# A change to a kernel

A Trainium2 kernel in raw Bass. Each change is traced through the code before it is run; then its result is given, and at the end why.

## The inputs

From the reference program:

~~~python
kernel_name = 'mk_flamingo_gated_d1_seqx_r4_c4e83a'
~~~

The reference program's inputs, by name, type and shape:

~~~text
x: float32 [8, 512, 256]
ctx_1024: float32 [8, 512, 256]
g_xattn: float32 [1]
g_ffn: float32 [1]
L0_xattn_Wq: float32 [256, 256]
L0_xattn_Wk: float32 [256, 256]
L0_xattn_Wv: float32 [256, 256]
L0_xattn_Wo: float32 [256, 256]
L0_ffn_Wg: float32 [256, 8]
L0_ffn_bg: float32 [8]
L0_ffn_W1: float32 [8, 256, 256]
L0_ffn_b1: float32 [8, 256]
L0_ffn_W2: float32 [8, 256, 256]
L0_ffn_b2: float32 [8, 256]
~~~

## The kernel

This version passes the check below. Parts that the changes do not touch are left out, as marked.

~~~python
from contextlib import ExitStack
import concourse.bass as bass
from concourse import mybir
ALU = mybir.AluOpType
ACT = mybir.ActivationFunctionType
AX = mybir.AxisListType
F32 = mybir.dt.float32
BF16 = mybir.dt.bfloat16
I32 = mybir.dt.int32
U32 = mybir.dt.uint32
P = 128
D = 256
KC = D // P
H = 16
EPS = 1e-5
T8 = 8
E = 8
DE = D + E
RING = 8
OUT = 8
EARLY = 2 * RING
SPREAD = 16 * T8
WARM = 7
LATE = 16 * (E // 2) * 3
W1 = KC * D + KC
W1_RING = 4
CAPPED = "an expert in the table is a count of at most E entries, capped at E - 1 where the table is made"
AHEAD = 3
YL_ORDER = (0, 2, 1)
TAB_TURNS = (EARLY // W1_RING - 2, 6)
MEAN, RSTD, TOK = D + E, D + E + 1, D + E + 2
ROW = D + E + 4
C_ID, C_TRI, C_REV, C_BASE, C_TRI8 = 0, P, 2 * P, 2 * P + 8, 2 * P + 16
C_TOK = C_TRI8 + 64
C_NUM = C_TOK + 32
C_BLK = C_NUM + E * 32
C_END = C_BLK + 2
def wait(eng, sem, value):
    if isinstance(value, int) and value <= 0:
        return
    eng.wait_ge(sem, value)
def wait_apart(eng, sem, value, passed):
    if isinstance(value, int) and value <= 0:
        return
    eng.wait_ge(sem, value)
    eng.sem_inc(passed, 1)
class Steps:
    def __init__(self, eng, sem, call, per_call):
        self.eng, self.sem, self.base, self.per, self.at = eng, sem, call * per_call, per_call, 0
    def then(self, ins, passed=None):
        ins.then_inc(self.sem, 1)
        self.at += 1
        assert self.at <= self.per
        if passed is None:
            self.eng.wait_ge(self.sem, self.base + self.at)
        else:
            wait_apart(self.eng, self.sem, self.base + self.at, passed)
def flamingo_block(nc, x, x_t, ctx_t, g_x, g_f, w_kv, w_qg, w_o, wo_t, bg, w1b, w2, b2, consts, out):
    tokens = x.shape[0]
    tiles = tokens // P
    pairs = tiles // 2
    region = P + tokens
    blocks = tiles + E - 1
    last_pair = pairs - 1
    last_batch = pairs // 2 - 1
# ... lines 66 to 68 left out
    rows = nc.dram_tensor("routed_rows", (E * region, ROW), F32).ap()
    with ExitStack() as stack:
        def sb(name, shape, dt=F32):
            return stack.enter_context(nc.sbuf_tensor("sb_" + name, shape, dt))
        def ps(name, shape):
            return stack.enter_context(nc.psum_tensor("ps_" + name, shape, F32))
        def sem(name):
            return stack.enter_context(nc.semaphore(name))
# ... lines 77 to 161 left out
        to = ps("to", [P, 512])
# ... lines 163 to 168 left out
        lap_ps = qo[:, 960:992]
        def rows_of(j):
            return xs[j // 2][:, 2 * (j % 2):2 * (j % 2) + 2, :]
        def row_numbers(m):
            first = 4 if isinstance(m, int) and m == last_batch else 0
            return pos_i[:, first:first + 4]
        def rank_ps(m, first, end):
            bank = av if isinstance(m, int) and m == last_batch - 1 else qo[:, 448:512]
            return bank[:, first:end]
        cst_in, gate_in, late_in = sem("cst_in"), sem("gate_in"), sem("late_in")
        first_in = sem("first_in")
# ... lines 180 to 190 left out
        passed_dve, passed_pool = sem("passed_dve"), sem("passed_pool")
        ln_step, ln_var, ln_pow, qn_done = sem("ln_step"), sem("ln_var"), sem("ln_pow"), sem("qn_done")
        q_done, kv_done, k0_done = sem("q_done"), sem("kv_done"), sem("k0_done")
        yq_out, yk_out, yv_out = sem("yq_out"), sem("yk_out"), sem("yv_out")
        score_done = sem("score_done")
        max_done, sub_done, exp_done = sem("max_done"), sem("sub_done"), sem("exp_done")
        at_done, at_out = sem("at_done"), sem("at_out")
        sum_done, inv_done, rt_done = sem("sum_done"), sem("inv_done"), sem("rt_done")
        av_done = sem("av_done")
        om_done = sem("om_done")
        cn_done, ot_done, ot_out, wo_done = sem("cn_done"), sem("ot_done"), sem("ot_out"), sem("wo_done")
        res_step, res_var, res_pow = sem("res_step"), sem("res_var"), sem("res_pow")
        pick_step, oh_done, rank_done = sem("pick_step"), sem("oh_done"), sem("rank_done")
        pos_step, rank_read, pos_done = sem("pos_step"), sem("rank_read"), sem("pos_done")
        routed = sem("routed")
        pad_in = sem("pad_in")
        tab_step, tab_done, turned = sem("tab_step"), sem("tab_done"), sem("turned")
        left_done, taken_step, lap_step = sem("left_done"), sem("taken_step"), sem("lap_step")
        lap_done, lap_spread = sem("lap_done"), sem("lap_spread")
        xb_in = [sem(f"xb_in{i}") for i in range(RING)]
        w1_done = sem("w1_done")
        xbn_done, xbt_done, xbt_out = sem("xbn_done"), sem("xbt_done"), sem("xbt_out")
        h_done, gelu_done = sem("h_done"), sem("gelu_done")
        y_done, yb_done, yf_done, yl_done = sem("y_done"), sem("yb_done"), sem("yf_done"), sem("yl_done")
        stored = [sem(f"stored{i}") for i in range(OUT)]
        ident = cst[:, C_ID:C_ID + P]
        block = stack.enter_context(nc.Block(no_gpsimd_drain=True))
        def slots(eng, pre, slot, end=None, first=2, last=2, step=2):
            pre()
            for k in range(first):
                slot(k, k % step, k // 2)
            with eng.Fori(0, (pairs - first - last) // step) as turn:
                for k in range(first, first + step):
                    slot(step * turn + k, k % step, step // 2 * turn + k // 2)
            for k in range(pairs - last, pairs - 2 if end else pairs):
                slot(k, k % step, k // 2)
            if end:
                end()
        def has(k, shift):
            return not isinstance(k, int) or 0 <= k + shift < pairs
        def block_slots(eng, slot, skew, first=EARLY):
            with eng.Fori(first // RING, blocks // RING) as turn:
                for q in range(RING):
                    slot(RING * turn + q, q, turn)
            for b in range(blocks - blocks % RING, blocks + skew):
                slot(b, b % RING, b // RING)
        def divide(eng, n):
            eng.wait_ge(om_done, n + 1)
            eng.wait_ge(rt_done, n + 1)
            wait(eng, ot_done, n)
            eng.tensor_tensor(cn[:].rearrange("p u h i -> p h u i"), om[:].rearrange("p h (u i) -> p h u i", u=2),
                              rt[:].rearrange("p (u i) -> p u i", u=2).unsqueeze(1).broadcast_to([P, H, 2, H]),
                              ALU.mult).then_inc(cn_done, 1)
        def landed(sems, q, t, ahead, count):
            return sems[(q + ahead) % 2], count * (t + (q + ahead) // 2 + 1)
        def load_x(eng, n, i, count):
            wait(eng, x_in[i], count)
            eng.dma_start(x_sb[:, bass.ds(2 * n, 2), 0:D], x_v[:, bass.ds(2 * n, 2), :]).then_inc(x_in[i], 16)
        def load_ct(eng, n, i):
            wait(eng, kv_done, n - 1 if not isinstance(n, int) or n > 1 else 0)
            eng.dma_start(ct[i][:].rearrange("p a b c -> p (a b c)"),
                          ctx_t[bass.ds(n, 1)].rearrange("a p f -> p (a f)")).then_inc(ct_in[i], 16)
        def load_xt(eng, n, i):
            wait(eng, q_done, n - 1 if not isinstance(n, int) or n > 1 else 0)
            eng.dma_start(xt[i][:].rearrange("p a b c -> p (a b c)"),
                          x_t[bass.ds(n, 1)].rearrange("a p f -> p (a f)")).then_inc(xt_in[i], 16)
        def spread_k(eng, n, i, blocks_of):
            eng.wait_ge(yk_out, n + 1)
            for t in blocks_of:
                eng.dma_start(kb[i][H * t:H * t + H, t, :], y_k[i][H * t:H * t + H, :]).then_inc(kb_in[i], 16)
        def spread_v(eng, n, i, blocks_of):
            wait(eng, av_done, n - 1 if not isinstance(n, int) or n > 1 else 0)
            eng.wait_ge(yv_out, n + 1)
            for t in blocks_of:
# ... lines 265 to 267 left out
        def _(sp):
            def late_w2(e):
                sp.dma_start(w2_sb[:, bass.ds(e, 2)], w2[:, bass.ds(e, 2)]).then_inc(late_in, 16)
            def late_w1(e):
                sp.dma_start(w1_all[:, bass.ds(e, 2), :], w1b.rearrange("e p f -> p e f")[:, bass.ds(e, 2)]).then_inc(late_in, 16)
# ... lines 273 to 292 left out
            def slot(k, q):
                spread_k(sp, k + 2, q, range(T8))
                spread_v(sp, k + 2, q, range(T8))
# ... lines 296 to 299 left out
            with sp.Fori(1, E // 2 + 1) as turn:
                late_w2(2 * turn - 2)
                slot(2 * turn, 0)
                late_b2(2 * turn - 2)
                slot(2 * turn + 1, 1)
            for k in range(E + 2, pairs - 2):
                late_w1(2 * (k - E - 2))
                spread_k(sp, k + 2, k % 2, range(T8))
                spread_v(sp, k + 2, k % 2, range(0, T8, 2) if k + 2 == last_pair else range(T8))
            def fetch(b, q, turn):
                row = sp.value_load(tab[0:1, 0, bass.ds(b, 1)], min_val=0, max_val=(E - 1) * region + tokens)
                wait(sp, yf_done, b - RING + 1)
                sp.dma_start(xb[q], rows[bass.ds(row, P), :]).then_inc(xb_in[q], 16)
            sp.wait_ge(tab_done, TAB_TURNS[0])
            sp.wait_ge(routed, 32 * (last_pair - 3))
            for b in range(EARLY):
                fetch(b, b % RING, b // RING)
            sp.wait_ge(tab_done, sum(TAB_TURNS))
            sp.wait_ge(routed, 32 * pairs)
            sp.wait_ge(pad_in, 16 * E // 2)
            block_slots(sp, fetch, 0)
            for i in range(OUT):
                sp.wait_ge(stored[i], 16 * ((blocks + OUT - 1 - i) // OUT))
        @block.tensor
        def _(pe):
            def project_kv(n, i, s):
                for kc in range(KC):
                    last = pe.matmul(pr[:, s * 512:(s + 1) * 512], lhsT=ct[i][:, kc, s, :], rhs=wkv[:, :, kc, :],
                                     start=(kc == 0), stop=(kc == KC - 1))
                if s == 1:
                    last.then_inc(kv_done, 1)
            def project_first_k():
                for kc in range(KC):
                    if kc == 0:
                        pe.wait_ge(first_in, 32)
                    else:
                        pe.wait_ge(ct_in[0], 16)
                        pe.wait_ge(wkv_in[0], 16)
# ... lines 338 to 341 left out
            def project_first_v(s):
# ... lines 343 to 345 left out
                if s == 1:
                    last.then_inc(kv_done, 1)
            def project_264(src, w, dst, done, halves=(0, 1)):
                for s in halves:
                    for kc in range(KC):
                        last = pe.matmul(dst[:, s * 512:s * 512 + DE], lhsT=src[:, kc, s, :], rhs=w[:, kc, :],
                                         start=(kc == 0), stop=(kc == KC - 1))
                if 1 in halves:
                    last.then_inc(done, 1)
            def project_q(n, i):
                wait(pe, qn_done, n)
                wait(pe, res_step, 3 * (n - 3) + 1 if not isinstance(n, int) or n > 2 else 0)
                project_264(xt[i], wqg_c, qo, q_done)
            def project_q_last():
                pe.wait_ge(xt_in[1], 16 * (pairs // 2))
                pe.wait_ge(yk_out, pairs)
                pe.wait_ge(yv_out, pairs)
                project_264(xt[1], wqg_c, pr, q_done)
            def scores(n, i):
# ... lines 365 to 413 left out
            def project_o_14(s):
                if s == 0:
                    pe.wait_ge(ot_out, last_pair)
                    pe.wait_ge(qn_done, pairs)
                project_264(ot_14, wog, pr, wo_done, (s,))
            def project_o_15(s):
                if s == 0:
                    pe.wait_ge(ot_out, pairs)
                    pe.wait_ge(res_step, 3 * (last_pair - 2) + 1)
                project_264(ot, wog, qo, wo_done, (s,))
            def ranks(m):
                pe.wait_ge(oh_done, m + 1)
                if isinstance(m, int) and m == last_batch - 1:
                    pe.wait_ge(om_done, pairs)
                pe.matmul(rank_ps(m, 0, 5 * E), lhsT=tri[:], rhs=oh_b[:].rearrange("p s e -> p (s e)"), start=True, stop=False)
                for s in range(4):
                    last = pe.matmul(rank_ps(m, (s + 1) * E, 5 * E), lhsT=ones[:],
                                     rhs=oh_b[:, s].unsqueeze(1).broadcast_to([P, 4 - s, E]), start=False, stop=(s == 3))
                last.then_inc(rank_done, 1)
            def slot(k, q, t):
                pe.wait_ge(*landed(kb_in, q, t, 0, SPREAD))
                scores(k, q)
                if has(k, 2):
                    pe.wait_ge(*landed(ct_in, q, t, 2, 16))
                    pe.wait_ge(yk_out, k + 2)
                    pe.wait_ge(yv_out, k + 2)
                    project_kv(k + 2, q, 0)
                if has(k, -1):
                    transpose_o(k - 1)
                if has(k, 1):
                    pe.wait_ge(*landed(xt_in, q, t, 1, 16))
                    project_q(k + 1, 1 - q)
                transpose_a(k)
                if has(k, 2):
                    project_kv(k + 2, q, 1)
                if has(k, -1):
                    project_o(k - 1)
                if q == 1 and has(k, -3):
                    ranks(t - 1)
                if isinstance(k, int) and k == 0:
                    wo_gates()
                pe.wait_ge(*landed(vb_in, q, t, 0, SPREAD))
                values(k, q)
# ... lines 457 to 463 left out
            def warm():
                pe.wait_ge(const_step, 1)
                for _ in range(WARM):
                    pe.matmul(av[:, 0:P], lhsT=mean_w[:], rhs=mean_w[:], start=True, stop=True)
            def pre():
                warm()
                project_first_k()
                pe.wait_ge(wq_in, 16)
                for kc in range(KC):
                    last = pe.matmul(qo[:, 0:DE], lhsT=mean_w[:], rhs=wqg[:, kc, :], start=(kc == 0), stop=(kc == KC - 1))
                last.then_inc(mean_done, 1)
                pe.wait_ge(wkv_in[1], 16)
                project_first_v(0)
                pe.wait_ge(wqg_ok, 1)
                pe.wait_ge(xt_in[0], 16)
                project_q(0, 0)
                project_first_v(1)
                pe.wait_ge(ct_in[1], 16)
                pe.wait_ge(yk_out, 1)
                project_kv(1, 1, 0)
                pe.wait_ge(yv_out, 1)
                project_kv(1, 1, 1)
                pe.wait_ge(cst_in, 16)
                pe.wait_ge(zero_ok, 1)
            def end():
                n = last_pair - 1
                pe.wait_ge(kb_in[0], SPREAD * (pairs // 2))
                scores(n, 0)
                project_q_last()
                transpose_o(n - 1)
                transpose_a(n)
                project_o_13(0)
                pe.wait_ge(vb_in[0], SPREAD * (pairs // 2))
                values(n, 0)
                pe.wait_ge(kb_in[1], SPREAD * (pairs // 2))
                scores(n + 1, 1)
                transpose_o(n)
                project_o_13(1)
                project_o_14(0)
                transpose_a(n + 1)
                project_o_14(1)
                pe.wait_ge(vb_in[1], SPREAD * (pairs // 2))
                values(n + 1, 1)
                pe.wait_ge(late_in, LATE)
                pe.wait_ge(tab_done, TAB_TURNS[0])
                transpose_b(0, 0)
                transpose_b(1, 1)
                layer1(0, 0, 0)
                transpose_o(n + 1)
                layer1(1, 1, 0)
                transpose_b(2, 0)
                project_o_15(0)
                ranks(last_batch - 1)
                project_o_15(1)
                layer2(0, 0)
                transpose_b(3, 1)
            def transpose_b(b, i):
                pe.wait_ge(xbn_done, b + 1)
                wait(pe, xbt_out, b - 1)
                if isinstance(b, int) and b == 0:
                    pe.wait_ge(res_step, 3 * (last_pair - 1) + 1)
                for kc in range(KC):
                    last = pe.transpose(x_t_ps[i][:, kc * P:(kc + 1) * P], xbn[i][:, kc * P:(kc + 1) * P], ident)
                last.then_inc(xbt_done, 1)
            def layer1(b, q, turn):
                i = q % 2
                pe.wait_ge(xbt_out, b + 1)
                pe.wait_ge(w1_done, b + 1)
                wait(pe, gelu_done, b - 1)
                for ic in range(KC):
                    for kc in range(KC):
                        last = pe.matmul(h_ps[i][:, ic * P:(ic + 1) * P],
                                         lhsT=w1_sb[q % W1_RING][:, kc * D + ic * P:kc * D + (ic + 1) * P],
                                         rhs=xbt[i][:, kc, :], start=(kc == 0), stop=(kc == KC - 1))
                last.then_inc(h_done, 1)
            def layer2(b, i):
                ex = pe.value_load(tab[0:1, 1, bass.ds(b, 1)], min_val=0, max_val=E - 1)
                pe.wait_ge(gelu_done, b + 1)
                if isinstance(b, int) and b > blocks - AHEAD + 1:
                    pe.wait_ge(yf_done, b - 1)
                else:
                    wait(pe, yb_done, b - 1)
                if isinstance(b, int) and b == 0:
                    pe.wait_ge(rank_read, 2 * last_batch)
                if isinstance(b, int) and b == 1:
                    pe.wait_ge(ot_out, pairs)
                parts = y_last if isinstance(b, int) and b == blocks - 1 else [(y_ps[i], 0, D)]
                for dst, first, end in parts:
                    for ic in range(KC):
                        last = pe.matmul(dst, lhsT=ht[i][:, ic, :],
                                         rhs=w2_sb[:, bass.ds(ex, 1), ic, first:end].rearrange("p a d -> p (a d)"),
                                         start=(ic == 0), stop=(ic == KC - 1))
                    last.then_inc(y_done, 1)
            def expert_slot(b, q, turn):
                i = q % 2
                known = isinstance(b, int)
                if not known or b < blocks:
                    layer1(b, q, turn)
                if not known or b > 0:
                    layer2(b - 1, 1 - i)
                if not known or b + 2 < blocks:
                    transpose_b(b + 2, i)
            slots(pe, pre, slot, end)
            for b in range(2, EARLY):
                if b == 5:
                    layer1(5, 5, 0)
                    layer2(4, 0)
                    pe.wait_ge(res_step, 3 * last_pair + 1)
                    ranks(last_batch)
                    transpose_b(7, 1)
                else:
                    expert_slot(b, b % RING, b // RING)
                if b == RING + 6:
                    pe.wait_ge(lap_done, 1)
                    pe.matmul(lap_ps, lhsT=ones[:], rhs=lap_d[:], start=True, stop=True).then_inc(lap_spread, 1)
            block_slots(pe, expert_slot, 1)
        @block.scalar
        def _(act):
            def scale_q(n, src=qo):
                act.wait_ge(q_done, n + 1)
                act.wait_ge(ln_pow, n + 1)
                wait(act, yq_out, n)
                act.copy(x_sb[:, bass.ds(2 * n, 2), D:DE], src[:].rearrange("p (s c) -> p s c", s=2)[:, :, D:DE])
                for s in range(2):
                    last = act.activation(q_n[:, s, :], src[:, 512 * s:512 * s + D], ACT.Copy, scale=rstd[:, s:s + 1])
                last.then_inc(qn_done, 1)
            def exps(n):
                act.wait_ge(sub_done, n + 1)
                act.activation(pe_x[:], pe_x[:], ACT.Exp, scale=float(H) ** -0.5).then_inc(exp_done, 1)
# ... lines 593 to 596 left out
            def copy_ot(n, dst=ot):
                act.wait_ge(ot_done, n + 1)
                if dst is ot:
                    wait(act, wo_done, n if not isinstance(n, int) or n < last_pair else n - 1)
                act.copy(dst[:].rearrange("p k s (c t) -> p k (s c) t", c=4),
                         to[:].rearrange("p (k t b) -> p k b t", k=KC, b=T8)).then_inc(ot_out, 1)
            def slot(k, q, t):
                if has(k, 3):
                    load_ct(act, k + 3, 1 - q)
                if has(k, 2):
                    load_x(act, k + 2, q, 16 * (t + 1))
                    load_xt(act, k + 2, q)
                exps(k)
                if has(k, -1):
                    copy_ot(k - 1)
                if has(k, 1):
                    scale_q(k + 1)
                copy_at(k)
            def pre():
                act.dma_start(wkv[:, 0, 0, :], w_kv[0][:, 0, :]).then_inc(first_in, 16)
                act.dma_start(wkv[:, 0, 1, :], w_kv[0][:, 1, :]).then_inc(wkv_in[0], 16)
                act.dma_start(wkv[:, 1], w_kv[1]).then_inc(wkv_in[1], 16)
                load_x(act, 0, 0, 0)
                act.wait_ge(const_step, 1)
                act.activation(gelu_0[:], mean_w[:, 0:2], ACT.Exp)
                load_x(act, 1, 1, 0)
                act.dma_start(wo_sb, w_o).then_inc(wo_in, 16)
                act.dma_start(wog[:, :, 0:D], wo_t).then_inc(wo_in, 16)
                act.dma_start(gates[:, 0:1], g_x.partition_broadcast(P)).then_inc(gate_in, 16)
                act.dma_start(gates[:, 1:2], g_f.partition_broadcast(P)).then_inc(gate_in, 16)
                act.dma_start(bg_sb[:], bg.partition_broadcast(P)).then_inc(gate_in, 16)
                act.wait_ge(zero_ok, 1)
                act.wait_ge(kb_clear[0], 1)
                spread_k(act, 0, 0, range(4))
                scale_q(0)
                load_ct(act, 2, 0)
                act.wait_ge(vb_clear[0], 1)
                spread_v(act, 0, 0, range(1, T8, 2))
                act.wait_ge(gate_in, 48)
                act.activation(tg[:], gates[:], ACT.Tanh).then_inc(tanh_ok, 1)
            def expert_slot(b, q, turn):
                i = q % 2
                known = isinstance(b, int)
                if not known or b < blocks:
                    gelu(b, q)
                if not known or b + 2 < blocks:
                    copy_xbt(b + 2, i)
                if not known and q == 1:
                    act.wait_ge(tab_done, turn + 1)
                if not known or b + 3 < blocks:
                    copy_w1(b + 3, q + 3)
# ... lines 648 to 663 left out
            def end():
                n = last_pair - 1
                exps(n)
                copy_ot(n - 1)
                copy_at(n)
                scale_q(n + 1, pr)
                spread_v(act, n + 1, 1, range(1, T8, 2))
                copy_ot(n, ot_14)
                exps(n + 1)
                copy_at(n + 1)
                act.activation(gelu_0[:], tg[:], ACT.Gelu)
                act.wait_ge(tab_done, TAB_TURNS[0])
                act.wait_ge(late_in, LATE)
                copy_w1(0, 0)
                copy_xbt(0, 0)
                copy_xbt(1, 1)
                copy_w1(1, 1)
                gelu(0, 0)
                copy_ot(n + 1)
                copy_xbt(2, 0)
                copy_w1(2, 2)
# ... lines 685 to 695 left out
        def _(dve):
# ... lines 697 to 712 left out
            def turn_v(n, i):
                dve.transpose(y_v[i][:].rearrange("p (t h) -> p h t", h=H),
                              pr[:].rearrange("p (s v h j) -> p v h s j", s=2, v=2, h=H)[:, 1]).then_inc(yv_out, 1)
# ... lines 716 to 728 left out
            def scores_of():
                return so[:].rearrange("p (t j) -> p t j", j=H)
            def largest(n):
                dve.wait_ge(score_done, n + 1)
                dve.tensor_reduce(mx[:], scores_of(), AX.X, ALU.max).then_inc(max_done, 1)
# ... lines 734 to 738 left out
            def sums(n):
                dve.wait_ge(exp_done, n + 1)
                dve.tensor_reduce(sm[:], pe_x[:].rearrange("p (t j) -> p t j", j=H), AX.X, ALU.add).then_inc(sum_done, 1)
# ... lines 742 to 746 left out
            def turn_inverse(n):
                dve.wait_ge(inv_done, n + 1)
                wait(dve, cn_done, n)
                dve.transpose(rt[:], rs[:]).then_inc(rt_done, 1)
# ... lines 751 to 754 left out
            def residual(n, j, src=qo):
                if isinstance(n, int) and n == last_pair - 1:
                    dve.wait_ge(routed, 32 * (n - 2))
                else:
                    wait(dve, routed, 32 * (n - 3) if not isinstance(n, int) or n > 3 else 0)
                if isinstance(n, int) and n == 0:
                    dve.wait_ge(tanh_ok, 1)
                dve.wait_ge(wo_done, n + 1)
                dve.scalar_tensor_tensor(rows_of(j)[:, :, 0:DE], src[:].rearrange("p (s c) -> p s c", s=2)[:, :, 0:DE],
                                         tg[:, 0:1], x_sb[:, bass.ds(2 * n, 2), :], ALU.mult, ALU.add).then_inc(res_step, 1)
            def stats_1(n, j):
                dve.wait_ge(res_step, 3 * n + 1)
                for s in range(2):
                    last = dve.bn_stats(st1[:, s, :], rows_of(j)[:, s, 0:D])
                last.then_inc(res_step, 1)
            def stats_2(n, j):
                wait_apart(dve, res_step, 3 * n + 2, passed_dve)
                for s in range(2):
                    last = dve.bn_aggr(rows_of(j)[:, s, MEAN:RSTD + 1], st1[:, s, :])
                last.then_inc(res_step, 1)
            def wide(ap):
                return ap.unsqueeze(1).broadcast_to([P, 4, E])
            def deep(ap):
                return ap.unsqueeze(2).broadcast_to([P, 4, E])
# ... lines 779 to 782 left out
            def pick_2(m):
                dve.wait_ge(pick_step, 6 * m + 1)
                dve.tensor_tensor(lg[:], lg[:], wide(bg_sb[:]), ALU.add).then_inc(pick_step, 1)
            def pick_3(m):
                dve.wait_ge(pick_step, 6 * m + 2)
                dve.tensor_reduce(lm[:], lg[:], AX.X, ALU.max).then_inc(pick_step, 1)
            def pick_4(m):
                dve.wait_ge(pick_step, 6 * m + 3)
                dve.tensor_tensor(le[:], lg[:], deep(lm[:]), ALU.is_equal).then_inc(pick_step, 1)
            def pick_5(m):
                dve.wait_ge(pick_step, 6 * m + 4)
                dve.tensor_tensor(le[:], le[:], wide(cst[:, C_REV:C_REV + E]), ALU.mult).then_inc(pick_step, 1)
            def pick_6(m):
                dve.wait_ge(pick_step, 6 * m + 5)
                dve.tensor_reduce(lw[:], le[:], AX.X, ALU.max).then_inc(pick_step, 1)
            def pick_7(m):
                dve.wait_ge(pick_step, 6 * m + 6)
                wait(dve, rank_done, m)
                dve.tensor_tensor(oh_b[:, 0:4, :], le[:], deep(lw[:]), ALU.is_equal).then_inc(oh_done, 1)
            def read_ranks(m):
                dve.wait_ge(rank_done, m + 1)
                dve.tensor_tensor(rb[:], rank_ps(m, 0, 4 * E).rearrange("p (s e) -> p s e", s=4), wide(base[:]), ALU.add).then_inc(rank_read, 1)
            def place_1(m):
                dve.wait_ge(rank_read, 2 * m + 1)
                dve.tensor_tensor(base[:], rank_ps(m, 4 * E, 5 * E), base[:], ALU.add).then_inc(rank_read, 1)
                dve.tensor_tensor(rb[:], rb[:], oh_b[:, 0:4, :], ALU.mult).then_inc(pos_step, 1)
            def place_2(m):
                dve.wait_ge(pos_step, 2 * m + 1)
                dve.tensor_reduce(pos[:], rb[:], AX.X, ALU.add).then_inc(pos_step, 1)
            def place_3(m):
                dve.wait_ge(pos_step, 2 * m + 2)
                if not isinstance(m, int) or m < last_batch:
                    wait(dve, routed, 64 * m)
                dve.tensor_copy(row_numbers(m), pos[:]).then_inc(pos_done, 1)
            b_num, b_rows = cst[:, C_BLK:C_BLK + 1], cst[:, C_BLK + 1:C_BLK + 2]
            def tab_wait(which, step):
                dve.wait_ge(tab_step, 8 * which + step)
# ... lines 820 to 825 left out
            def tab_2(which):
                tab_wait(which, 1)
                dve.tensor_reduce(nb[:], nbm[:], AX.X, ALU.add).then_inc(tab_step, 1)
# ... lines 829 to 838 left out
            def tab_4(which):
                tab_wait(which, 3)
                dve.tensor_reduce(cum[:, 0, :], cmm[:], AX.X, ALU.add).then_inc(tab_step, 1)
# ... lines 842 to 856 left out
            def tab_8(which):
                tab_wait(which, 7)
                dve.tensor_reduce(tab_f[:, 0, 0:1], at_row[:], AX.X, ALU.add).then_inc(tab_step, 1)
# ... lines 860 to 867 left out
            def taken_1():
                tab_wait(0, 5)
                dve.tensor_scalar(cum_e[:], cum[:], float(EARLY), None, ALU.min).then_inc(taken_step, 1)
            def taken_2():
                dve.wait_ge(taken_step, 1)
                dve.tensor_tensor(taken[:], cum_e[:, 0, :], cum_e[:, 1, :], ALU.subtract).then_inc(taken_step, 1)
# ... lines 874 to 877 left out
            def lap_1():
                dve.wait_ge(tab_done, sum(TAB_TURNS))
                dve.scalar_tensor_tensor(past[:], slack[:], b_rows, mine[:], ALU.add, ALU.mult).then_inc(lap_step, 1)
            def lap_2():
                dve.wait_ge(lap_step, 1)
                dve.tensor_reduce(lap[:], past[:], AX.X, ALU.add).then_inc(lap_step, 1)
            def lap_3():
                dve.wait_ge(lap_step, 2)
                dve.tensor_scalar(lap_d[:], cst[:, C_ID:C_ID + 32], lap[:], None, ALU.mult).then_inc(lap_done, 1)
            def lap_4():
                dve.wait_ge(lap_spread, 1)
                dve.tensor_scalar(skip[:, EARLY:EARLY + 32], lap_ps, b_num, 2.0 * tokens, ALU.is_gt, ALU.mult).then_inc(lap_step, 1)
            def norm_b(b, q, turn):
                i = q % 2
# ... lines 892 to 895 left out
            def experts(b):
                _, four = nc.values_load_multi_w_load_instructions(tab[0:1, 1, bass.ds(b, 4)], engines=[mybir.EngineType.DVE],
                                                                   min_val=0, max_val=E - 1,
                                                                   skip_runtime_bounds_check_because=CAPPED)
                return four
            def finish(b, q, nth, ex):
                i, j = q % 2, q % OUT
                if ex is None:
                    ex = dve.value_load(tab[0:1, 1, bass.ds(b, 1)], min_val=0, max_val=E - 1)
                dve.wait_ge(y_done, b + 1)
                wait(dve, stored[j], 16 * nth)
                dve.tensor_tensor(yo[i][:], y_ps[i],
                                  b2_sb[:, bass.ds(ex, 1), :].rearrange("p a d -> p (a d)"), ALU.add).then_inc(yb_done, 1)
                dve.tensor_tensor(tok_i[j][:], xb[q][:, TOK:TOK + 1], skip[:, bass.ds(b, 1)], ALU.add)
                dve.wait_ge(yb_done, b + 1)
                dve.scalar_tensor_tensor(yf[j], yo[i][:], tg[:, 1:2], xb[q][:, 0:D], ALU.mult, ALU.add).then_inc(yf_done, 1)
            def yl(b):
                return y_q[:].rearrange("p a b h -> p (a b h)")[:, 0:D] if b == blocks - 1 else yo[b % 2][:]
            def prepare(b):
                j = b % OUT
                x_b = xb[b % RING]
                ex = dve.value_load(tab[0:1, 1, b:b + 1], min_val=0, max_val=E - 1)
                if b < blocks - 1:
                    dve.wait_ge(yf_done, b - 1)
                dve.wait_ge(stored[j], 16 * (b // OUT))
                dve.scalar_tensor_tensor(yl(b), b2_sb[:, bass.ds(ex, 1), :].rearrange("p a d -> p (a d)"), tg[:, 1:2],
                                         x_b[:, 0:D], ALU.mult, ALU.add).then_inc(yl_done, 1)
                dve.tensor_tensor(tok_i[j][:], x_b[:, TOK:TOK + 1], skip[:, b:b + 1], ALU.add)
            def finish_ahead(b):
                i, j = b % 2, b % OUT
                dve.wait_ge(yl_done, YL_ORDER.index(b - (blocks - AHEAD)) + 1)
                parts = y_last if b == blocks - 1 else [(y_ps[i], 0, D)]
                for nth, (src, first, end) in enumerate(parts):
# ... lines 929 to 931 left out
            def slot(k, c, t):
                batch = t - 1 if c % 2 == 1 and has(k, -3) else None
                q = c % 2
                j1, j2, rows_b = (c - 1) % 4, (c - 2) % 4, xs[(c - 3) % 4 // 2]
                if has(k, -1):
                    turn_o(k - 1)
                if has(k, -2):
                    stats_1(k - 2, j2)
                    stats_2(k - 2, j2)
                largest(k)
                shift(k)
                sums(k)
                if batch is not None:
                    pick_1(batch, rows_b)
                invert(k)
                if batch is not None:
                    pick_2(batch)
                turn_inverse(k)
                if batch is not None:
                    pick_3(batch)
                    pick_4(batch)
                    pick_5(batch)
                    pick_6(batch)
                    pick_7(batch)
                if has(k, 1):
                    turn_q(k + 1)
                if has(k, 2):
                    stats_x_1(k + 2, q, t + 1)
                    wait_k(q, t)
                    turn_k(k + 2, q)
                if batch is not None:
                    read_ranks(batch)
                    place_1(batch)
                if has(k, 2):
                    stats_x_2(k + 2)
                if batch is not None:
                    place_2(batch)
                if has(k, 2):
                    wait_v(q, t)
                    turn_v(k + 2, q)
                if batch is not None:
                    place_3(batch)
                if isinstance(k, int) and k == 0:
                    setup_late()
                if has(k, -1):
                    residual(k - 1, j1)
            def end():
                n, m = last_pair - 1, last_batch - 1
                turn_o(n - 1)
                stats_1(n - 2, (n - 2) % 4)
                stats_2(n - 2, (n - 2) % 4)
                largest(n)
                shift(n)
                tab_1(0, m)
                sums(n)
                tab_2(0)
                invert(n)
                tab_3(0)
                turn_inverse(n)
                tab_4(0)
                tab_5(0)
                turn_q(n + 1)
                tab_6(0)
                tab_7(0)
                turn_o(n)
                divide(dve, n)
                tab_8(0)
                tab_9(0)
                tab_10(0)
                largest(n + 1)
                shift(n + 1)
                residual(n - 1, (n - 1) % 4)
                stats_1(n - 1, (n - 1) % 4)
                sums(n + 1)
                stats_2(n - 1, (n - 1) % 4)
                invert(n + 1)
                residual(n, n % 4, pr)
                norm_b(0, 0, 0)
                norm_b(1, 1, 0)
                turn_inverse(n + 1)
                stats_1(n, n % 4)
                turn_o(n + 1)
                divide(dve, n + 1)
                stats_2(n, n % 4)
                pick_1(m, xs[m % 2])
                norm_b(2, 2, 0)
                pick_2(m)
                taken_1()
                pick_3(m)
                taken_2()
                pick_4(m)
                taken_3()
                pick_5(m)
                pick_6(m)
                pick_7(m)
                norm_b(3, 3, 0)
                four[:] = experts(0)
                read_ranks(m)
                place_1(m)
                residual(n + 1, (n + 1) % 4)
                place_2(m)
                stats_1(n + 1, (n + 1) % 4)
                place_3(m)
                stats_2(n + 1, (n + 1) % 4)
            def wait_k(q, t):
                dve.wait_ge(*landed(kb_in, q, t, 0, SPREAD))
            def wait_v(q, t):
                dve.wait_ge(*landed(vb_in, q, t, 0, SPREAD))
            def pre():
                dve.memset(mean_w[:], 1.0 / D).then_inc(const_step, 1)
                dve.memset(neg_half[:], -0.5)
                dve.memset(ones[:], 1.0)
                dve.memset(y_q[:, :, 1, :], 0.0)
                dve.memset(at[:, :, 1, :], 0.0).then_inc(zero_ok, 1)
                dve.memset(kb[0][:].rearrange("p t f -> p (t f)"), 0.0).then_inc(kb_clear[0], 1)
                for i in range(2):
                    dve.memset(xs[i][:, :, TOK + 1], 0.0)
                dve.memset(oh_b[:, 4, :], 0.0)
                dve.memset(tab_f[:], 0.0)
                dve.memset(skip[:], 0.0)
                dve.memset(pad_row[:], 0.0).then_inc(const_step, 1)
                turn_first(0)
                dve.wait_ge(wq_in, 16)
                dve.wait_ge(mean_done, 1)
                dve.tensor_tensor(wqg_c[:], wqg[:], qo[:, 0:DE].unsqueeze(1).broadcast_to([P, KC, DE]),
                                  ALU.subtract).then_inc(wqg_ok, 1)
                stats_x_1(0, 0, 0)
                stats_x_2(0)
                turn_first(1)
                stats_x_1(1, 1, 0)
                stats_x_2(1)
                turn_q(0)
                turn_k(1, 1)
                turn_v(1, 1)
                dve.wait_ge(cst_in, 16)
                dve.tensor_copy(tri[:], cst[:, C_TRI:C_TRI + P])
                dve.wait_ge(const_step, 2)
                dve.tensor_copy(base[:], cst[:, C_BASE:C_BASE + E])
                dve.memset(pad_row[:, TOK:TOK + 1], 2.0 * tokens).then_inc(consts_ok, 1)
# ... lines 1071 to 1074 left out
            four = []
            def ahead(b, q, turn):
                if not isinstance(b, int) or b + 3 < blocks:
                    norm_b(b + 3, (q + 3) % RING, turn + (q + 3) // RING)
            def behind(b, q, turn):
                known = isinstance(b, int)
                if q % 4 == 1 and (not known or 1 < b <= blocks - 3):
                    four[:] = experts(b - 1)
                ex = four[(q - 1) % 4] if four and (known or q > 0) else None
                if known and b > blocks - AHEAD:
                    finish_ahead(b - 1)
                elif not known or b > 0:
                    finish(b - 1, (q - 1) % RING, RING // OUT * turn + (q - 1) // OUT, ex)
                if known and blocks - AHEAD <= b < blocks - 1:
                    prepare(b)
                if known and b == blocks - AHEAD:
                    prepare(blocks - 1)
            def expert_slot(b, q, turn):
                ahead(b, q, turn)
                behind(b, q, turn)
            slots(dve, pre, slot, end, first=6, step=4)
            dve.wait_ge(late_in, LATE)
            m = last_batch
            expert_slot(1, 1, 0)
            ahead(2, 2, 0)
            pick_1(m, xs[m % 2])
            pick_2(m)
            pick_3(m)
            behind(2, 2, 0)
            ahead(3, 3, 0)
            pick_4(m)
            pick_5(m)
            pick_6(m)
            behind(3, 3, 0)
            ahead(4, 4, 0)
            pick_7(m)
            behind(4, 4, 0)
            ahead(5, 5, 0)
            read_ranks(m)
            place_1(m)
            place_2(m)
            place_3(m)
            behind(5, 5, 0)
            ahead(6, 6, 0)
            tab_1(1, m + 1)
            tab_2(1)
            behind(6, 6, 0)
            ahead(7, 7, 0)
            tab_2b()
            tab_3(1)
            tab_4(1)
# ... lines 1126 to 1137 left out
            behind(10, 2, 1)
            for b in range(RING + 3, EARLY):
                if b == RING + 4:
                    lap_1()
                    lap_2()
                    lap_3()
                if b == RING + 7:
                    lap_4()
                expert_slot(b, b % RING, b // RING)
            dve.wait_ge(lap_step, 3)
            block_slots(dve, expert_slot, 1)
        @block.gpsimd
        def _(pool):
            def pow_x(n):
                wait(pool, qn_done, n)
                wait_apart(pool, ln_step, 2 * n + 2, passed_pool)
                pool.tensor_scalar(ve[:], mv[:, :, 1], EPS, None, ALU.add).then_inc(ln_var, 1)
                pool.wait_ge(ln_var, n + 1)
                pool.tensor_tensor(rstd[:], ve[:], neg_half[:], ALU.pow).then_inc(ln_pow, 1)
            def pow_x1(n, j):
                wait(pool, res_pow, n)
                wait_apart(pool, res_step, 3 * n + 3, passed_pool)
                pool.tensor_scalar(ve1[:], rows_of(j)[:, :, RSTD], EPS, None, ALU.add).then_inc(res_var, 1)
                pool.wait_ge(res_var, n + 1)
                pool.tensor_tensor(rows_of(j)[:, :, RSTD], ve1[:], neg_half[:], ALU.pow).then_inc(res_pow, 1)
            def route_tile(j, s, batch):
                c = 2 * (j % 2) + s
                pool.indirect_dma_start(rows, bass.IndirectOffsetOnAxis(ap=row_numbers(batch)[:, c:c + 1], axis=0),
                                        rows_of(j)[:, s, :], None).then_inc(routed, 16)
            def route(j, batch):
                wait_apart(pool, pos_done, batch + 1, passed_pool)
                for s in range(2):
                    route_tile(j, s, batch)
            def route_nth(batch, i):
                if i == 0:
                    wait_apart(pool, pos_done, batch + 1, passed_pool)
                route_tile(2 * (batch % 2) + i // 2, i % 2, batch)
            def slot(k, c, t):
                if has(k, -1):
                    divide(pool, k - 1)
                if has(k, -2):
                    pow_x1(k - 2, (c - 2) % 4)
                if has(k, -4):
                    route(c, t - 2)
                if has(k, 2):
                    pow_x(k + 2)
            def end():
                n, m = last_pair - 1, last_batch - 1
                divide(pool, n - 1)
                for j in range(2):
                    route(2 * ((m - 1) % 2) + j, m - 1)
                pow_x1(n - 2, (n - 2) % 4)
                pow_x1(n - 1, (n - 1) % 4)
                pow_x1(n, n % 4)
                for i in range(2):
                    route_nth(m, i)
                pow_x1(n + 1, (n + 1) % 4)
                for i in range(2, 4):
                    route_nth(m, i)
            def pre():
                pool.memset(vb[0][:].rearrange("p t f -> p (t f)"), 0.0).then_inc(vb_clear[0], 1)
                pool.memset(kb[1][:].rearrange("p t f -> p (t f)"), 0.0).then_inc(kb_clear[1], 1)
                pool.wait_ge(zero_ok, 1)
                pow_x(0)
                pool.memset(vb[1][:].rearrange("p t f -> p (t f)"), 0.0).then_inc(vb_clear[1], 1)
                pow_x(1)
            limit = pool.to_reg(tokens - 1)
            def store(b, q, turn):
                j = q % OUT
                if isinstance(b, int) and b >= EARLY:
                    pool.wait_ge(yf_done, b + 1)
                else:
                    wait_apart(pool, yf_done, b + 1, passed_pool)
                pool.indirect_dma_start(out, bass.IndirectOffsetOnAxis(ap=tok_i[j][:, 0:1], axis=0),
                                        yf[j], None, bounds_check=limit, oob_is_err=False).then_inc(stored[j], 16)
            slots(pool, pre, slot, end, first=4, last=4, step=4)
            for b in range(EARLY):
                store(b, b % RING, b // RING)
                if b == 3:
                    for i in range(4):
                        route_nth(last_batch, i)
                        if i % 2 == 1:
                            pool.wait_ge(routed, 32 * pairs - 16 * (3 - i))
                elif b % 2 == 1:
                    pool.wait_ge(stored[(b - 1) % OUT], 16 * ((b - 1) // OUT + 1))
            block_slots(pool, store, 0)
def kernel(x, ctx_1024, g_xattn, g_ffn, L0_xattn_Wq, L0_xattn_Wk, L0_xattn_Wv, L0_xattn_Wo, L0_ffn_Wg,
           L0_ffn_bg, L0_ffn_W1, L0_ffn_b1, L0_ffn_W2, L0_ffn_b2):
    import concourse.bacc as bacc
    import numpy as np
    from concourse.bass_utils import run_bass_kernel_spmd
    a = {k: np.asarray(v) for k, v in locals().items() if k in (
        "x", "ctx_1024", "g_xattn", "g_ffn", "L0_xattn_Wq", "L0_xattn_Wk", "L0_xattn_Wv", "L0_xattn_Wo",
        "L0_ffn_Wg", "L0_ffn_bg", "L0_ffn_W1", "L0_ffn_b1", "L0_ffn_W2", "L0_ffn_b2")}
    shape = a["x"].shape
    tokens = shape[0] * shape[1]
    tiles = tokens // P
    pairs = tiles // 2
    region = P + tokens
    def chunked(w):
        return np.moveaxis(w.reshape(w.shape[:-2] + (KC, P, w.shape[-1])), -3, -2)
    ctx_t = a["ctx_1024"].reshape(P, pairs, 2, KC, P).transpose(1, 4, 3, 2, 0).reshape(pairs, P, KC * 2 * P)
    x_t = a["x"].reshape(P, pairs, 2, KC, P).transpose(1, 4, 3, 2, 0).reshape(pairs, P, KC * 2 * P)
    w_kv = np.stack([chunked(a["L0_xattn_Wk"].T), chunked(a["L0_xattn_Wv"].T)])
    w_qg = chunked(np.concatenate([a["L0_xattn_Wq"].T, a["L0_ffn_Wg"]], axis=1))
    w1 = chunked(a["L0_ffn_W1"]).reshape(E, P, KC * D)
    b1 = a["L0_ffn_b1"].reshape(E, KC, P).transpose(0, 2, 1)
    w1b = np.concatenate([w1, b1], axis=2)
    w2 = chunked(a["L0_ffn_W2"]).transpose(1, 0, 2, 3)
    p = np.arange(P)
    consts = np.zeros((P, C_END), np.float32)
    consts[:, C_ID:C_ID + P] = np.eye(P)
    consts[:, C_TRI:C_TRI + P] = p[:, None] < p[None, :]
    consts[:, C_REV:C_REV + E] = E - np.arange(E)
    consts[:, C_BASE:C_BASE + E] = region * np.arange(E) + P
    consts[:, C_TRI8:C_TRI8 + E * E] = (np.arange(E)[None, :] <= np.arange(E)[:, None]).reshape(-1)
    consts[:, C_TOK:C_TOK + tiles] = tiles * p[:, None] + np.arange(tiles)[None, :]
    consts[:, C_NUM:C_NUM + E * 32] = (region * np.arange(E)[:, None] + P + P * np.arange(32)[None, :]).reshape(-1)
    consts[:, C_BLK:C_BLK + 2] = np.stack([p, P * p], axis=1)
    ins = {
        "x_in": a["x"].reshape(tokens, D), "xt_in_": x_t, "ctx_in": ctx_t, "gx_in": a["g_xattn"], "gf_in": a["g_ffn"],
        "wkv_in": w_kv, "wqg_in": w_qg, "wo_in_": chunked(a["L0_xattn_Wo"]),
        "wot_in": chunked(a["L0_xattn_Wo"].T), "bg_in": a["L0_ffn_bg"], "w1_in_": w1b,
        "w2_in": w2, "b2_in": a["L0_ffn_b2"].reshape(-1), "consts_in": consts,
    }
    ins = {k: np.ascontiguousarray(v) for k, v in ins.items()}
    nc = bacc.Bacc("TRN2", target_bir_lowering=False, num_devices=1)
    aps = [nc.dram_tensor(k, v.shape, mybir.dt.from_np(v.dtype), kind="ExternalInput").ap() for k, v in ins.items()]
    out = nc.dram_tensor("out_rows", (tokens, D), F32, kind="ExternalOutput").ap()
    flamingo_block(nc, *aps, out)
    r = run_bass_kernel_spmd(nc, [ins], core_ids=[0])
    return r.results[0]["out_rows"].reshape(shape)
~~~

## The check

Each version is built for the chip and then run in the instruction-level simulator with its race detector on. The run must end, and the outputs must be finite and agree with the reference within bounds. A version can fail by a data race, a semaphore race, a deadlock, NaN or inf, wrong values, a read of memory that it has not written, or a refusal by the build. The simulator fills memory that was never written with NaN and refuses most reads of bytes that still belong to an earlier tile. The race detector takes semaphore waits and drains, with what follows from them, as order. Queue order serves between TensorE's matmuls and transposes, except in the row-tile case below; on another engine it does not order a compute instruction's write after an earlier compute instruction's read, whatever the distance. It also counts as data races, when nothing orders them, two engines on one PSUM bank and 32-partition quadrant, reads included; two matmuls from different row tiles of one tiling mode into one bank and quadrant; and two Pool instructions in which different Q7 cores both read or both write the same 16 partitions, the cores being counted from each operand's start partition. A wait on an engine's compute instruction covers its earlier compute instructions. Most reads of SBUF or PSUM bytes last written under another tensor's name are refused, padding included.

## Change 1, to the kernel above

~~~diff
--- before.py
+++ after.py
@@ -26,7 +26,7 @@
 W1_RING = 4
 CAPPED = "an expert in the table is a count of at most E entries, capped at E - 1 where the table is made"
 AHEAD = 3
-YL_ORDER = (0, 2, 1)
+YL_ORDER = (2, 0, 1)
 TAB_TURNS = (EARLY // W1_RING - 2, 6)
 MEAN, RSTD, TOK = D + E, D + E + 1, D + E + 2
 ROW = D + E + 4
@@ -203,6 +203,7 @@
         pick_step, oh_done, rank_done = sem("pick_step"), sem("oh_done"), sem("rank_done")
         pos_step, rank_read, pos_done = sem("pos_step"), sem("rank_read"), sem("pos_done")
         routed = sem("routed")
+        routed_odd = sem("routed_odd")
         pad_in = sem("pad_in")
         tab_step, tab_done, turned = sem("tab_step"), sem("tab_done"), sem("turned")
         left_done, taken_step, lap_step = sem("left_done"), sem("taken_step"), sem("lap_step")
@@ -315,7 +316,8 @@
             for b in range(EARLY):
                 fetch(b, b % RING, b // RING)
             sp.wait_ge(tab_done, sum(TAB_TURNS))
-            sp.wait_ge(routed, 32 * pairs)
+            sp.wait_ge(routed, 32 * pairs - 64)
+            sp.wait_ge(routed_odd, 64)
             sp.wait_ge(pad_in, 16 * E // 2)
             block_slots(sp, fetch, 0)
             for i in range(OUT):
@@ -567,9 +569,9 @@
             for b in range(2, EARLY):
                 if b == 5:
                     layer1(5, 5, 0)
-                    layer2(4, 0)
                     pe.wait_ge(res_step, 3 * last_pair + 1)
                     ranks(last_batch)
+                    layer2(4, 0)
                     transpose_b(7, 1)
                 else:
                     expert_slot(b, b % RING, b // RING)
@@ -1028,10 +1030,10 @@
                 four[:] = experts(0)
                 read_ranks(m)
                 place_1(m)
+                place_2(m)
+                place_3(m)
                 residual(n + 1, (n + 1) % 4)
-                place_2(m)
                 stats_1(n + 1, (n + 1) % 4)
-                place_3(m)
                 stats_2(n + 1, (n + 1) % 4)
             def wait_k(q, t):
                 dve.wait_ge(*landed(kb_in, q, t, 0, SPREAD))
@@ -1087,7 +1089,7 @@
                     finish(b - 1, (q - 1) % RING, RING // OUT * turn + (q - 1) // OUT, ex)
                 if known and blocks - AHEAD <= b < blocks - 1:
                     prepare(b)
-                if known and b == blocks - AHEAD:
+                if known and b == blocks - AHEAD - 1:
                     prepare(blocks - 1)
             def expert_slot(b, q, turn):
                 ahead(b, q, turn)
@@ -1106,8 +1108,8 @@
             pick_5(m)
             pick_6(m)
             behind(3, 3, 0)
+            pick_7(m)
             ahead(4, 4, 0)
-            pick_7(m)
             behind(4, 4, 0)
             ahead(5, 5, 0)
             read_ranks(m)
@@ -1160,18 +1162,20 @@
                 pool.tensor_scalar(ve1[:], rows_of(j)[:, :, RSTD], EPS, None, ALU.add).then_inc(res_var, 1)
                 pool.wait_ge(res_var, n + 1)
                 pool.tensor_tensor(rows_of(j)[:, :, RSTD], ve1[:], neg_half[:], ALU.pow).then_inc(res_pow, 1)
-            def route_tile(j, s, batch):
+            def route_tile(j, s, batch, done):
                 c = 2 * (j % 2) + s
                 pool.indirect_dma_start(rows, bass.IndirectOffsetOnAxis(ap=row_numbers(batch)[:, c:c + 1], axis=0),
-                                        rows_of(j)[:, s, :], None).then_inc(routed, 16)
+                                        rows_of(j)[:, s, :], None).then_inc(done, 16)
             def route(j, batch):
                 wait_apart(pool, pos_done, batch + 1, passed_pool)
                 for s in range(2):
-                    route_tile(j, s, batch)
+                    route_tile(j, s, batch, routed)
             def route_nth(batch, i):
                 if i == 0:
                     wait_apart(pool, pos_done, batch + 1, passed_pool)
-                route_tile(2 * (batch % 2) + i // 2, i % 2, batch)
+                route_tile(2 * (batch % 2) + i // 2, i % 2, batch, routed_odd if i % 2 else routed)
+            def late_routed(batch, i):
+                return 64 * (last_batch - 1) + 32 * (batch - last_batch + 1) + 16 * (i // 2 + 1)
             def slot(k, c, t):
                 if has(k, -1):
                     divide(pool, k - 1)
@@ -1184,16 +1188,18 @@
             def end():
                 n, m = last_pair - 1, last_batch - 1
                 divide(pool, n - 1)
-                for j in range(2):
-                    route(2 * ((m - 1) % 2) + j, m - 1)
+                route(2 * ((m - 1) % 2), m - 1)
                 pow_x1(n - 2, (n - 2) % 4)
+                route(2 * ((m - 1) % 2) + 1, m - 1)
                 pow_x1(n - 1, (n - 1) % 4)
                 pow_x1(n, n % 4)
-                for i in range(2):
-                    route_nth(m, i)
+                route_nth(m, 0)
                 pow_x1(n + 1, (n + 1) % 4)
-                for i in range(2, 4):
-                    route_nth(m, i)
+                route_nth(m, 1)
+                pool.wait_ge(routed, late_routed(m, 1))
+                route_nth(m, 2)
+                route_nth(m, 3)
+                pool.wait_ge(routed, late_routed(m, 3))
             def pre():
                 pool.memset(vb[0][:].rearrange("p t f -> p (t f)"), 0.0).then_inc(vb_clear[0], 1)
                 pool.memset(kb[1][:].rearrange("p t f -> p (t f)"), 0.0).then_inc(kb_clear[1], 1)
@@ -1214,13 +1220,17 @@
             for b in range(EARLY):
                 store(b, b % RING, b // RING)
                 if b == 3:
+                    pool.wait_ge(stored[2], 16)
                     for i in range(4):
                         route_nth(last_batch, i)
                         if i % 2 == 1:
-                            pool.wait_ge(routed, 32 * pairs - 16 * (3 - i))
+                            pool.wait_ge(routed, late_routed(last_batch, i))
                 elif b % 2 == 1:
                     pool.wait_ge(stored[(b - 1) % OUT], 16 * ((b - 1) // OUT + 1))
-            block_slots(pool, store, 0)
+            for b in range(EARLY, blocks):
+                store(b, b % RING, b // RING)
+                if b % 2 == 1 and b < blocks - 3:
+                    pool.wait_ge(stored[(b - 1) % OUT], 16 * ((b - 1) // OUT + 1))
 def kernel(x, ctx_1024, g_xattn, g_ffn, L0_xattn_Wq, L0_xattn_Wk, L0_xattn_Wv, L0_xattn_Wo, L0_ffn_Wg,
            L0_ffn_bg, L0_ffn_W1, L0_ffn_b1, L0_ffn_W2, L0_ffn_b2):
     import concourse.bacc as bacc
~~~

### Trace

1. The hunks, in order.
 - `YL_ORDER` becomes (2, 0, 1): from its indices come the counts that `finish_ahead` expects on `yl_done`.
 - A new semaphore `routed_odd`.
 - SP: the last wait becomes `routed` 32 * pairs - 64 plus `routed_odd` 64.
 - PE at b == 5: `layer2(4, 0)` moves behind `ranks(last_batch)` (bank `qo[:, 448:512]`, `y_ps[0]`).
 - DVE `end`: `place_2`/`place_3` move ahead of `residual(n + 1)` (`pos`, `pos_i`, `routed`).
 - DVE `behind`: `prepare(blocks - 1)` moves one slot earlier (`y_q`, `xb[6]`, `tok_i[6]`).
 - DVE: `pick_7(m)` moves ahead of `ahead(4)` (`oh_b`).
 - Pool: `route_tile` takes its semaphore; `late_routed` is new.
 - Pool `end`: the routes interleave with `pow_x1` and gain waits.
 - Pool tail: a wait on `stored[2]`, new route waits, and an unrolled store loop with waits.

2. Sizes. The names `project_o_13`, `ot_14` and `project_o_15` fit last_pair = 15. So pairs = 16, tiles = 32, tokens = 4096, blocks = 39, last_batch = 7. The DVE's `block_slots` loop covers b = 16..31, and 32..39 are plain integers.

3. `YL_ORDER` against the calls. At b = 35, `prepare(38)` raises `yl_done` to 1. At b = 36, `blocks - AHEAD <= b` gives `prepare(36)`, count 2. At b = 37, `finish_ahead(36)` comes first, then `prepare(37)`, count 3. `YL_ORDER.index(b - 36) + 1` gives 36 → 2, 37 → 3, 38 → 1. All three agree, and the first wait of 2 is met before `prepare(37)` is needed.

4. Does `prepare(38)` at b = 35 read `xb[6]` before it has landed? `expert_slot` runs `ahead(35)` first, which is `norm_b(38, 6, ...)`; its body is partly left out. It normalises that block, and every other printed reader of `xb` relies on it for landing. The fetch of 38 needs `yf_done` 31, given by `finish(30)` at b = 31, so no cycle arises. `tok_i[6]`: `stored[6]` must reach 16 * 4 = 64, from blocks 6, 14, 22 and 30, all issuable by then. `yl(38)` lies in `y_q`, not in `yo`, so `finish(34)` and `finish(35)` do not touch it. Attention's use of `y_q` is far behind, through the score and output chain. The store of 38 waits for `yf_done` 39, which covers the earlier `tok_i` write. `tab` and `skip` were settled before the loop. `prepare(36)` still follows `finish(35)` and waits for `yf_done` 35, the last reader of `yo[0]`. This hunk holds.

5. Totals on the routing semaphores. `route` serves batches 0 to 5: 12 pairs * 32 = 384 on `routed`. Batches 6 and 7 go through `route_nth`: i = 0, 2 on `routed` (2 * 32 = 64) and i = 1, 3 on `routed_odd` (4 * 16 = 64). The final `routed` is 448 = 512 - 64, so both SP waits are reachable and full. `late_routed(6, 1)` = 384 + 0 + 16 = 400 and `late_routed(6, 3)` = 416. `late_routed(7, 1)` = 384 + 32 + 16 = 432, and `late_routed(7, 3)` = 448. Each is exactly the count after the even DMA before it.

6. Can increments of batch 6 meet a wait meant for batch 5? The Trainium skill, on DMA, warns that two DMAs in flight on one semaphore can satisfy each other's wait. `route_nth(6, 0)` follows `pow_x1(14)`, which waits for `res_step` 45. That lies behind `residual(14)`, which waits for `routed` 32 * 12 = 384. All of batch 5 has therefore landed first. Each later even DMA is waited for before the next even one. The odd ones have only one wait, for their full total of 64. The SP's early wait of 384 is met by the same twelve pairs.

7. `residual(15)` also waits for `routed` 384, and `place_3(6)` now comes before it, so `pos_done` 7 can release batch 6 ahead of that wait. Could a later increment be what meets it? The DVE itself passed 384 in `residual(14)` and again in `place_3(6)` (64 * 6). The value is already there on every schedule, so this closes.

8. Do unfinished odd DMAs have a source overwritten? Batch 6 reads `pos_i[:, 0:4]` and `xs[0]`. `place_3(7)` writes `pos_i[:, 4:8]`, since `first = 4` for `last_batch`. `residual(14)` and `residual(15)` write `rows_of(2)` and `rows_of(3)`, which are `xs[1]`, after 384. `pow_x1(15)` writes `rows_of(3)`, not read by batch 6. No printed line writes `xs[0]` afterwards. The SP reads the remaining rows only after both totals.

9. Pool `end` for a deadlock. `route(2)` (pair 10), `pow_x1(12)` needing `res_step` 39, `route(3)` (pair 11), `pow_x1(13)` needing 42, `pow_x1(14)` needing 45. `residual(13)` waits for `routed` 320, pairs 0..9, already issued; `place_3(5)` had that wait before `pos_done` 6. `residual(14)` needs pair 11, issued before `pow_x1(14)`. `route_nth(6, 0)` needs `pos_done` 7, now ahead of `residual(15)`. `pow_x1(15)` needs `stats_2(15)`, which follows without needing the Pool. There is no cycle.

10. DVE `place_2`/`place_3` moved. `place_2(6)` waits for `pos_step` 13 and `place_3(6)` for 14, both from the instruction just before in the chain; those waits cover the older reads of `pos` as well. `stats_1(15)` keeps its wait on `res_step` 46, which covers `stats_2(14)`'s reads of `st1`.

11. PE at b == 5. `layer1(5)`, then `ranks(7)` needs `oh_done` 8. `pick_7(7)` now follows `behind(3)`, i.e. `finish(2)`, which needs `y_done` 3 from `layer2(2)` in slot 3. `pick_7` needs `rank_done` 7, given in `end`. The DVE then runs `norm_b(7)` and `finish(3)` (`layer2(3)`, in slot 4), and `read_ranks(7)` needs `rank_done` 8. `finish(4)` needs `layer2(4)`, which comes right after `ranks(7)`. `transpose_b(7)` needs `norm_b(7)`, not held by the PE. The chain runs through.

12. Does `layer2(4)` share a bank with `rank_ps(7)` while the DVE reads it? The lines placing `y_ps` are left out. `layer2(0)` waits for `rank_read` 14, the end of reads of `av`, and not for `residual(15)`, which reads both halves of `qo`. That fits `y_ps[0]` outside `qo`. `layer2(4)` keeps its own waits on `gelu_done` 5 and `yb_done` 3.

13. `pick_7` earlier: it waits for `pick_step` 48, which covers `pick_6` and the earlier DVE reads of `oh_b`; `rank_done` 7 covers the matmul reads. `ahead(4)` between did not supply anything to it.

14. Pool tail. At b = 3, `stored[2]` 16 comes from `store(2)`, already issued. `route_nth(7, 0)` waits for `pos_done` 8, which follows `finish(3)` only, and no DVE wait there needs a later store. The unrolled loop stores 16..38 once each. At b = 17 it waits for `stored[0]` 16 * 3 = 48, from blocks 0, 8 and 16; at b = 35, for `stored[2]` 16 * 5 = 80, from 2, 10, 18, 26 and 34. The SP's final counts stay equal to the stores per slot. `store` with an integer b >= EARLY uses the plain wait on `yf_done`, legal as for 32..38 before.

15. Weighing. No fault was found on any schedule. The riskiest new access is the overlap of odd routing DMAs with later work, closed by `sp.wait_ge(routed_odd, 64)` and by `first = 4` in `row_numbers`. Next is `prepare(38)` reading `xb[6]`, closed by `ahead` running before `behind`. What remains uncertain is the unseen placement of `y_ps`. The forecast is that the version passes.

Verdict before the run: it passes the check (chance of passing: 82 in 100).

### Result

The version passed the check. It also gave the right result on a Trainium2 chip.

## Why change 1 passed

A near version failed with a semaphore race:

~~~text
SemaphoreRace: Pool (I-5266) waits for semaphore $166 routed >= 400, which can be met by Pool (I-5254) (incremented it to 400) and also by Pool (I-5263) (incremented it to 416): on hardware the wait may pass after either.
~~~

From that version to this one:

~~~diff
--- before.py
+++ after.py
@@ -204,4 +204,5 @@
         pos_step, rank_read, pos_done = sem("pos_step"), sem("rank_read"), sem("pos_done")
         routed = sem("routed")
+        routed_odd = sem("routed_odd")
         pad_in = sem("pad_in")
         tab_step, tab_done, turned = sem("tab_step"), sem("tab_done"), sem("turned")
@@ -316,5 +317,6 @@
                 fetch(b, b % RING, b // RING)
             sp.wait_ge(tab_done, sum(TAB_TURNS))
-            sp.wait_ge(routed, 32 * pairs)
+            sp.wait_ge(routed, 32 * pairs - 64)
+            sp.wait_ge(routed_odd, 64)
             sp.wait_ge(pad_in, 16 * E // 2)
             block_slots(sp, fetch, 0)
@@ -1161,16 +1163,18 @@
                 pool.wait_ge(res_var, n + 1)
                 pool.tensor_tensor(rows_of(j)[:, :, RSTD], ve1[:], neg_half[:], ALU.pow).then_inc(res_pow, 1)
-            def route_tile(j, s, batch):
+            def route_tile(j, s, batch, done):
                 c = 2 * (j % 2) + s
                 pool.indirect_dma_start(rows, bass.IndirectOffsetOnAxis(ap=row_numbers(batch)[:, c:c + 1], axis=0),
-                                        rows_of(j)[:, s, :], None).then_inc(routed, 16)
+                                        rows_of(j)[:, s, :], None).then_inc(done, 16)
             def route(j, batch):
                 wait_apart(pool, pos_done, batch + 1, passed_pool)
                 for s in range(2):
-                    route_tile(j, s, batch)
+                    route_tile(j, s, batch, routed)
             def route_nth(batch, i):
                 if i == 0:
                     wait_apart(pool, pos_done, batch + 1, passed_pool)
-                route_tile(2 * (batch % 2) + i // 2, i % 2, batch)
+                route_tile(2 * (batch % 2) + i // 2, i % 2, batch, routed_odd if i % 2 else routed)
+            def late_routed(batch, i):
+                return 64 * (last_batch - 1) + 32 * (batch - last_batch + 1) + 16 * (i // 2 + 1)
             def slot(k, c, t):
                 if has(k, -1):
@@ -1193,8 +1197,8 @@
                 pow_x1(n + 1, (n + 1) % 4)
                 route_nth(m, 1)
-                pool.wait_ge(routed, 64 * m + 16)
+                pool.wait_ge(routed, late_routed(m, 1))
                 route_nth(m, 2)
                 route_nth(m, 3)
-                pool.wait_ge(routed, 64 * m + 48)
+                pool.wait_ge(routed, late_routed(m, 3))
             def pre():
                 pool.memset(vb[0][:].rearrange("p t f -> p (t f)"), 0.0).then_inc(vb_clear[0], 1)
@@ -1221,5 +1225,5 @@
                         route_nth(last_batch, i)
                         if i % 2 == 1:
-                            pool.wait_ge(routed, 32 * pairs - 16 * (3 - i))
+                            pool.wait_ge(routed, late_routed(last_batch, i))
                 elif b % 2 == 1:
                     pool.wait_ge(stored[(b - 1) % OUT], 16 * ((b - 1) // OUT + 1))
~~~

The weak place is Pool `end`. After `route_nth(m, 1)` the queue waits for only the even DMA while the odd one may still be in flight.

In the near version both raised `routed`. With m = 6, `64 * m + 16` is 400, while 384 + 16 + 16 = 416 had been issued. The message names two increments, to 400 and to 416, that can meet that wait; likely they are `route_nth(6, 0)` and `route_nth(6, 1)`. The wait `64 * m + 48` = 432, with 448 issued, had the same form, but the message does not reach it.

The deciding rule is in the message and in the Trainium skill on DMA: a semaphore shared by two DMAs in flight does not say which one landed, because each climbs in increments of its engines.

Here `routed_odd if i % 2 else routed` keeps the odd DMAs off `routed`. The waits of `late_routed`, 400, 416, 432 and 448, each equal everything issued on `routed` by then. `routed_odd` is waited on once, for its full 64, and SP adds `routed` at 448.

The kernel before the change also shared `routed`, but its Pool `end` had no wait on `routed`, and it waited in the tail for 480 and 512, the whole issued count each time.

The trace in hindsight. The forecast was right. Steps 5 and 6 decided it: they recount `routed` to 448 and `routed_odd` to 64, and show that each `late_routed` wait equals the total issued on its semaphore. Step 12 rested on left-out lines for the place of `y_ps`, and step 4 partly on the unseen body of `norm_b`; step 2 inferred pairs = 16 from names, which the message's 400 and 416 fit. The pass and the chip run leave no sign of a bank conflict from the moved `layer2(4, 0)` or of a missing landing wait before `prepare(38)`, though the lines themselves remain unprinted.

To carry over. When a change adds a wait for an earlier DMA while a later one is still in flight, compare the awaited value with everything issued so far on that semaphore. If it is smaller, and the later DMA's increment is ordered neither after the wait nor after the increments that the wait counts, the later DMA needs a semaphore other than the awaited one, or the wait has to be for the whole issued count.
